# A change to a kernel

A Trainium2 kernel in raw Bass. Each change is traced through the code before it is run; then its result is given, and at the end why.

## The inputs

From the reference program:

~~~python
kernel_name = 'mk_macaron_d1_jaxref_r8_68ff08'
_drawn_inputs = setup_inputs
def setup_inputs(seed: int=0):
    np.random.seed(seed)
    _w = jnp.asarray
    def _L0_attn_setup():
        import jax, jax.numpy as jnp
        import numpy as np
        D_MODEL = 128
        N_HEADS = 16
        D_K = D_MODEL // N_HEADS
        THETA = 10000.0
        def _rope(x, pos):
            half = D_K // 2
            inv_freq = THETA ** (-jnp.arange(0, half, dtype=jnp.float32) * 2.0 / D_K)
            ang = pos[:, None].astype(jnp.float32) * inv_freq[None, :]
            cos, sin = (jnp.cos(ang), jnp.sin(ang))
            x1, x2 = (x[..., 0::2], x[..., 1::2])
            r1 = x1 * cos - x2 * sin
            r2 = x1 * sin + x2 * cos
            out = jnp.stack([r1, r2], axis=-1).reshape(x.shape)
            return out
        key = jax.random.key(seed)
        ks = jax.random.split(key, 5)
        b, s = (4, 256)
        sc = 1.0 / np.sqrt(D_MODEL)
        return {'x': jax.random.normal(ks[0], (b, s, D_MODEL), dtype=jnp.float32), 'Wq': jax.random.normal(ks[1], (D_MODEL, D_MODEL), dtype=jnp.float32) * sc, 'Wk': jax.random.normal(ks[2], (D_MODEL, D_MODEL), dtype=jnp.float32) * sc, 'Wv': jax.random.normal(ks[3], (D_MODEL, D_MODEL), dtype=jnp.float32) * sc, 'Wo': jax.random.normal(ks[4], (D_MODEL, D_MODEL), dtype=jnp.float32) * sc}
    _L0_attn_in = _L0_attn_setup()
    def _L0_ffn_setup():
        import jax, jax.numpy as jnp
        import numpy as np
        B, S, D, F, E = (4, 256, 128, 512, 8)
        LN_EPS = 1e-05
        key = jax.random.key(seed)
        ks = jax.random.split(key, 6)
        sc = 0.02
        return {'x': jax.random.normal(ks[0], (B, S, D), dtype=jnp.float32), 'Wr': jax.random.normal(ks[1], (D, E), dtype=jnp.float32) * sc, 'br': jnp.zeros((E,), jnp.float32), 'ln_g': jnp.ones((D,), jnp.float32), 'ln_b': jnp.zeros((D,), jnp.float32), 'W1': jax.random.normal(ks[2], (E, D, F), dtype=jnp.float32) * sc, 'b1': jnp.zeros((E, F), jnp.float32), 'W2': jax.random.normal(ks[3], (E, F, D), dtype=jnp.float32) * sc, 'b2': jnp.zeros((E, D), jnp.float32)}
    _L0_ffn_in = _L0_ffn_setup()
    _d = {'L0_attn_x': _L0_attn_in['x'], 'L0_attn_Wq': _L0_attn_in['Wq'], 'L0_attn_Wk': _L0_attn_in['Wk'], 'L0_attn_Wv': _L0_attn_in['Wv'], 'L0_attn_Wo': _L0_attn_in['Wo'], 'L0_ffn_Wr': _L0_ffn_in['Wr'], 'L0_ffn_br': _L0_ffn_in['br'], 'L0_ffn_ln_g': _L0_ffn_in['ln_g'], 'L0_ffn_ln_b': _L0_ffn_in['ln_b'], 'L0_ffn_W1': _L0_ffn_in['W1'], 'L0_ffn_b1': _L0_ffn_in['b1'], 'L0_ffn_W2': _L0_ffn_in['W2'], 'L0_ffn_b2': _L0_ffn_in['b2']}
    _x0 = _d['L0_attn_x']
    _d['L0_attn_x'] = jax.random.normal(jax.random.fold_in(jax.random.key(seed), 1), (4, 1024, 128), dtype=_x0.dtype)
    del _x0
    return _d
def setup_inputs(seed=0):
    import zlib
    import numpy as np
    out = dict(_drawn_inputs(seed))
    spreads = {'L0_ffn_br': (0.0, 0.381),
     'L0_ffn_ln_g': (1.0, 0.6),
     'L0_ffn_ln_b': (0.0, 0.8),
     'L0_ffn_b1': (0.0, 0.8),
     'L0_ffn_b2': (0.0, 0.452)}
    factors = {'L0_ffn_Wr': 2.753, 'L0_ffn_W1': 4.869, 'L0_ffn_W2': 3.81}
    for name, (base, spread) in spreads.items():
        noise = np.random.default_rng([zlib.crc32(name.encode()), seed]).standard_normal(out[name].shape)
        drawn = base * np.exp(spread * noise) if base else spread * noise
        out[name] = jnp.asarray(drawn.astype(out[name].dtype))
    for name, factor in factors.items():
        out[name] = (out[name] * factor).astype(out[name].dtype)
    return out
~~~

## The kernel

This version passes the check below. Parts that the changes do not touch are left out, as marked.

~~~python
from contextlib import ExitStack, contextmanager
import numpy as np
import concourse.bass as bass
from concourse import mybir
F32 = mybir.dt.float32
BF16 = mybir.dt.bfloat16
U32 = mybir.dt.uint32
I32 = mybir.dt.int32
U16 = mybir.dt.uint16
ALU = mybir.AluOpType
ACT = mybir.ActivationFunctionType
AX = mybir.AxisListType
B, S, D = 4, 1024, 128
H, DK = 16, 8
E, F = 8, 512
P = 128
NT = B * S // P
TB = S // P
FB = F // P
NS = NT + E - 1
EPS = 1e-5
SCALE = DK ** -0.5
NEG = -1e30
LOWEST = -3e38
QH = 4
NST = B * H // QH
RW = QH * DK
KINDS = 3
PR = KINDS * KINDS * DK
MR = KINDS
CH = 512
# ... lines 32 to 38 stand in the diff
WARM = (30, 16, 20, 11)
FILL = ((6, 14), 20, 1)
GATHER_AHEAD = 11
RING = 3
FIRST_ROOT = float(0x5f3759df)
CONST = {}
_at = 0
for _name, _width in (("ident", P), ("ramp", E), ("tri", E * E), ("partition", 1), ("place0", 1), ("item8", NS),
                      ("mask", P), ("cos", S), ("sin", S)):
    CONST[_name] = (_at, _at + _width)
    _at += _width
CONST_W = _at
HEAD_W = CONST["mask"][0]
TABLE = {}
_at = 0
for _name, _width in (("before", P), ("slot", P * TB), ("tile", NT * NT), ("column", NT),
                      ("earlier", 2 * (NT + 1) * E)):
    TABLE[_name] = (_at, _at + _width)
    _at += _width
TABLE_W = _at
def tables16():
    t = np.zeros((P, TABLE_W), np.float32)
# ... lines 61 to 64 left out
    put("slot", np.repeat(i, TB))
# ... lines 66 to 74 left out
def constants():
# ... lines 76 to 84 left out
    put("item8", np.arange(NS) - E)
# ... lines 86 to 88 left out
    angle = np.arange(S, dtype=np.float32)[None, :] * freq[:, None].astype(np.float32)
    row = (i % DK) // 2
    put("cos", np.cos(angle)[row])
    put("sin", np.sin(angle)[row] * np.where(i % 2 == 0, -1.0, 1.0)[:, None])
# ... lines 93 to 99 left out
def wait(eng, sem, value):
    if isinstance(value, int) and value <= 0:
        return
    eng.wait_ge(sem, value)
class Chain:
    def __init__(self, eng, sem):
        self.eng, self.sem, self.n = eng, sem, 0
    def __call__(self, ins):
        self.then(ins)
        self.join()
    def then(self, ins):
        self.n += 1
        ins.then_inc(self.sem, 1)
    def join(self):
        self.eng.wait_ge(self.sem, self.n)
class Kept:
    pass
def build(nc, x, Wp, Wr, br, ln, Wb1, W2, b2, const, tables, out):
    ctx = ExitStack()
    with ctx:
        def sb(name, shape, dt=F32):
            return ctx.enter_context(nc.sbuf_tensor(name, shape, dt))
        n = Kept()
        n.x, n.Wp, n.Wr, n.br, n.ln, n.Wb1, n.W2, n.b2, n.const, n.tables16 = (
            x, Wp, Wr, br, ln, Wb1, W2, b2, const, tables)
        n.tok = sb("tok", [P, NT, TW])
        n.cst = sb("cst", [P, CONST_W])
        n.identb = sb("identb", [P, P], BF16)
        n.centre = sb("centre", [P, P])
        n.wrc = sb("wrc", [P, E])
        n.onesb = sb("onesb", [P, P], BF16)
        n.wall = sb("wall", [P, 6 * D + 2 * E])
        n.wproj = [n.wall[:, i * D + (i == 5) * E:(i + 1) * D + (i == 5) * E] for i in range(6)]
        n.values_and_router = n.wall[:, 4 * D:5 * D + E]
        n.out_and_router = n.wall[:, 5 * D + E:6 * D + 2 * E]
        n.early = sb("early", [P, NT, E])
        n.wr = sb("wr", [P, E])
        n.gb = sb("gb", [P, 2])
        n.brb = sb("brb", [P, E])
# ... lines 139 to 145 stand in the diff
        n.qs = [sb("qs0", [PR + MR, QH * S], BF16)]
        n.vs = [sb(f"vs{i}", [P, TB, QH, 32]) for i in range(RING)]
        def c(name, rows=P):
# ... lines 149 to 156 stand in the diff
        n.table_loaded, n.router_loaded, n.weights_loaded = sem("table_loaded"), sem("router_loaded"), sem("weights_loaded")
        n.ring_init, n.first_stack_loaded = sem("ring_init"), sem("first_stack_loaded")
        n.ones_made, n.ident_loaded, n.centre_made, n.router_turned, n.router_centred = (sem(k) for k in (
            "ones_made", "ident_loaded", "centre_made", "router_turned", "router_centred"))
        n.c = c
        with nc.Block() as block:
            n.scattered = ffn(nc, n, block, 0, n.x_dram)
            attend(nc, n, block)
        with nc.Block() as block:
            ffn(nc, n, block, 1, out.rearrange("b s d -> (b s) d"))
def load_x(eng, n, b):
    eng.dma_start(n.tok[:, b * TB:(b + 1) * TB, 0:D],
                  n.x[b].rearrange("(n p) d -> p n d", p=P)).then_inc(n.x_loaded[b], 16)
LOADS = 7
def load_weights(sp, n):
    for b in range(B):
        sp.wait_ge(n.x_loaded[b], 16)
    for there, source in ((n.w1[:, :, :], n.Wb1), (n.w2[:, :, 0:FB * D], n.W2),
                          (n.w2[:, :, FB * D:], n.b2.partition_broadcast(P)),
                          (n.cst[:, HEAD_W:], n.const[:, HEAD_W:]),
                          (n.wall[:, 0:5 * D], n.Wp[:, 0:5, :].rearrange("p m d -> p (m d)")),
                          (n.wproj[5], n.Wp[:, 5, :]), (n.shared[:, 0, :], n.Wp[:, 6, :])):
        sp.dma_start(there, source).then_inc(n.weights_loaded, 16)
def first_block_pool(nc, pool, n):
    link = Chain(pool, n.ring_init)
# ... lines 182 to 189 left out
def ffn(nc, n, block, r, target):
    G = NT // CB
    with ExitStack() as ctx:
        def sb(name, shape, dt=F32):
            return ctx.enter_context(nc.sbuf_tensor(f"f{r}_{name}", shape, dt))
        def sem(name):
            return ctx.enter_context(nc.semaphore(f"f{r}_{name}"))
# ... lines 197 to 200 left out
        total, spread = sb("total", [P, NT]), sb("spread", [P, NT])
        shift, root, corr = (sb(k, [P, 2, NT]) for k in ("shift", "root", "corr"))
# ... lines 203 to 209 left out
        first, bound, tri = sb("first", [P, E]), sb("bound", [P, E]), sb("tri", [P, E, E])
# ... lines 211 to 213 left out
        upto, uptop = sb("upto", [P, NS, E]), sb("uptop", [P, NS, E])
        expert1, tile9, place_of, expert1p, mine = (sb(k, [P, NS]) for k in (
            "expert1", "tile9", "place_of", "expert1p", "mine"))
        item_expert, item_tile, item_ring = (sb(k, [1, NS], I32) for k in ("item_expert", "item_tile", "item_ring"))
        table = sb("table", [P, TABLE_W], BF16)
        spare = n.vals[:, :, :, :].rearrange("p s j w -> p (s j w)").bitcast(BF16)
        slot_is = spare[:, 0:NT * P].rearrange("p (q k t) -> p q k t", k=P, t=TB)
# ... lines 221 to 224 left out
        row = n.tok
# ... lines 226 to 230 left out
        def fixed(name, **dims):
            part = table[:, TABLE[name][0]:TABLE[name][1]]
            return part.rearrange("p (a b) -> p a b", **dims) if dims else part
        wide_ps = [psum(f"wide{i}") for i in range(2)]
        half_ps = [psum(f"half{i}") for i in range(2)]
        rank_ps, number_ps, logit_ps, spare_ps = psum("rank"), psum("number"), psum("logit"), psum("spare")
        psL = logit_ps[:, 0:NT * E].rearrange("p (n e) -> p n e", e=E)
        psR = rank_ps[:, 0:NT * E].rearrange("p (n e) -> p n e", e=E)
        psC = logit_ps[:, NT * E:(NT + 1) * E]
        psK = number_ps[:, 0:2 * P]
        psN = number_ps[:, 2 * P:2 * P + 2 * NT]
        psW = spare_ps[:, 0:P]
        psG = spare_ps[:, 2 * P:2 * P + E]
        psH = [(wide_ps[i], (logit_ps, spare_ps)[i]) for i in range(2)]
        psX = [half_ps[i][:, 0:P] for i in range(2)]
        psY = [k[:, 0:D] for k in (rank_ps, number_ps)]
        chain, turned, turned_copied, logits_done = (sem(k) for k in ("chain", "turned", "turned_copied", "logits_done"))
        multiplied, added = (sem(k) for k in ("multiplied", "added")) if r == 1 else (None, None)
        chosen, shifted, exp_done, counted, count_copied, ranks_done, rows_ready, rows_stored = (sem(k) for k in (
            "chosen", "shifted", "exp_done", "counted", "count_copied", "ranks_done", "rows_ready", "rows_stored"))
        table_read, tiles_found, low_made, slots_found, numbers_done, numbers_ready, experts_known = (
# ... lines 252 to 258 stand in the diff
        turns = [(n.tok, g, logits_done, CB * (g + 1)) for g in range(G)]
        if r == 1:
            turns = [(n.shared, g, multiplied, g + 1) for g in range(G)]
        WIDE = D + E
        attended = [[k[:, 0:2 * WIDE].rearrange("p (j c) -> p j c", c=WIDE) for k in (half_ps[i], (rank_ps, number_ps)[i])]
                    for i in range(2)]
        turn_of = {(source is n.shared, g): u for u, (source, g, _, _) in enumerate(turns)}
        def item(i):
            return 0 <= i < NS
        def tile_there(t):
            return 0 <= t < NT
        def hidden_at(i, f):
            return psH[i % 2][2 * f // FB][:, f * P:(f + 1) * P]
        def run(step):
            for i in range(-2, NS + 3):
                step(i)
        def values(engine, table, i, top, known):
            if i % VALUES == 0:
                last = min(i + VALUES, NS)
                _, loaded_ = nc.values_load_multi_w_load_instructions(
                    table[0:1, i:last], engines=[engine], min_val=0, max_val=top,
                    skip_runtime_bounds_check_because="counts of at most E, and tiles cut off at NT - 1")
                known.update(zip(range(i, last), loaded_))
        @block.vector
        def _(dve):
            link = Chain(dve, chain)
            if r == 0:
                nc.vector.memset(n.onesb[:, :], 1.0).then_inc(n.ones_made, 1)
                dve.wait_ge(n.ones_made, 1)
                dve.wait_ge(n.ident_loaded, 16)
                nc.vector.scalar_tensor_tensor(n.centre[:, :], n.onesb[:, :], -1.0 / D, n.c("ident"),
                                               ALU.mult, ALU.add).then_inc(n.centre_made, 1)
            def statistics():
                for t in range(NT):
                    g = t // CB
                    if r == 0 and t % TB == 0:
                        dve.wait_ge(n.x_loaded[t // TB], 16)
                    if r == 1 and t % CB == 0:
                        dve.wait_ge(multiplied, g + 1)
                        for i in range(2):
                            there_, both = slice(t + 2 * i, t + 2 * i + 2), attended[g % 2][i]
                            nc.vector.tensor_tensor(logit[:, there_, :], n.early[:, there_, :], both[:, :, D:], ALU.add)
                            x = n.tok[:, there_, 0:D]
# ... lines 302 to 311 stand in the diff
                link.then(nc.vector.tensor_tensor(var, sq_even, sq_odd, ALU.add))
                link(nc.vector.tensor_tensor(sm, even, odd, ALU.add))
                link(nc.vector.scalar_tensor_tensor(diff, diff, 0.25, diff, ALU.mult, ALU.mult))
                link(nc.vector.scalar_tensor_tensor(var, var, 1.0 / D, diff, ALU.mult, ALU.add))
                link.then(nc.vector.tensor_scalar(shift[:, 0, :], var, EPS, None, ALU.add))
                link(nc.vector.tensor_scalar(shift[:, 1, :], var, 1.0 + EPS, EPS * EPS, ALU.mult, ALU.add))
                link(nc.vector.tensor_scalar(ro.bitcast(I32), sh.bitcast(I32), 1, None, ALU.logical_shift_right))
                link(nc.vector.tensor_scalar(ro.bitcast(I32), ro.bitcast(I32), -1.0, FIRST_ROOT, ALU.mult, ALU.add))
                for _ in range(3):
                    link(nc.vector.scalar_tensor_tensor(co, ro, -0.5, ro, ALU.mult, ALU.mult))
                    link(nc.vector.tensor_tensor(co, co, sh, ALU.mult))
                    link(nc.vector.scalar_tensor_tensor(ro, co, 1.5, ro, ALU.add, ALU.mult))
            def choose():
                lg, ot, tp, pk = logit[:, :, :], other[:, :, :], top[:, :], pick[:, :]
                all_ = [P, NT, E]
                topb = tp.unsqueeze(2).to_broadcast(all_)
                rampb = n.c("ramp").unsqueeze(1).to_broadcast(all_)
                if r == 0:
                    dve.wait_ge(logits_done, NT)
                link(nc.vector.tensor_tensor(lg, psL if r == 0 else lg, root[:, 0, :].unsqueeze(2).to_broadcast(all_), ALU.mult))
                link(nc.vector.tensor_tensor(lg, lg, n.brb[:, :].unsqueeze(1).to_broadcast(all_), ALU.add))
                link(nc.vector.reduce_max(tp, lg, AX.X))
                link.then(nc.vector.tensor_tensor(ot, lg, topb, ALU.is_equal))
                nc.vector.tensor_tensor(lg, lg, topb, ALU.subtract).then_inc(shifted, 1)
                link.join()
# ... lines 337 to 343 left out
                nc.vector.tensor_scalar(n.tok[:, :, SCALE_AT], root[:, 1, :], 1.0, None, ALU.mult).then_inc(rows_ready, 1)
                nc.vector.scalar_tensor_tensor(n.tok[:, :, OFFSET_AT], total[:, :], -0.5, root[:, 1, :],
                                               ALU.mult, ALU.mult).then_inc(rows_ready, 1)
                nc.vector.tensor_scalar(n.tok[:, :, HALF_GATE], tp, 0.5, None, ALU.mult).then_inc(rows_ready, 1)
            def positions():
# ... lines 349 to 364 left out
                for q in range(NT // TB):
                    nc.vector.tensor_tensor(slot_is[:, q, :, :],
                                            slot[:, q * TB:(q + 1) * TB].unsqueeze(1).to_broadcast([P, P, TB]),
                                            fixed("slot", a=P, b=TB), ALU.is_equal).then_inc(slots_found, 1)
# ... lines 369 to 373 left out
                each_item = [P, NS, E]
# ... lines 375 to 408 left out
            def normalise(t):
                if tile_there(t):
                    dve.wait_ge(loaded[t % LR], 16 * (t // LR + 1))
                    wait(dve, x_turned, t - 1)
                    nc.vector.tensor_scalar(xn[t % 2][:, :], row[:, t, 0:D], row[:, t, SCALE_AT:SCALE_AT + 1],
                                            row[:, t, OFFSET_AT:OFFSET_AT + 1], ALU.mult, ALU.add).then_inc(x_normed, 1)
# ... lines 415 to 417 left out
                    wait(dve, y_done, i - 1)
                    for f in range(FB // 2):
                        last = nc.vector.tensor_scalar(hidT[i % 2][:, f * P:(f + 1) * P], hidden_at(i, f),
                                                       w1s[i % 4][:, F + f:F + f + 1], 0.0, ALU.add, ALU.max)
                    last.then_inc(h_low, 1)
            def weigh(i):
                if item(i):
                    dve.wait_ge(y_done, i + 1)
                    nc.vector.tensor_tensor(yb[i % 2][:, :], psY[i % 2],
                                            n.w2[:, ds(expert[i], 1), FB * D:].rearrange("p a d -> p (a d)"),
                                            ALU.add).then_inc(y_biased, 1)
            def own_gate(i):
                if item(i):
                    nc.vector.tensor_tensor(gate[:, i % 2:i % 2 + 1],
                                            row[:, ds(tile_of[i], 1), HALF_GATE:HALF_GATE + 1].rearrange("p a d -> p (a d)"),
                                            mine[:, i:i + 1], ALU.mult).then_inc(gated, 1)
            def add_x(i):
                if item(i):
                    dve.wait_ge(y_biased, i + 1)
                    dve.wait_ge(gated, i + 1)
                    wait(dve, y_ready, i)
# ... lines 439 to 444 stand in the diff
                    values(mybir.EngineType.DVE, item_tile, i, NT - 1, tile_of)
                low_hidden(i)
# ... lines 447 to 452 stand in the diff
        def _(pe):
            def turn(after, g):
                u = turn_of[after, g]
                wait(pe, turned_copied, u - 1)
                for j in range(CB):
                    last = nc.tensor.transpose(wide_ps[u % 2][:, j * P:(j + 1) * P],
                                               (n.shared if after else n.tok)[:, g * CB + j, 0:D], n.c("ident"))
                last.then_inc(turned, 1)
            def project(g):
                u = turn_of[True, g]
                pe.wait_ge(turned_copied, u + 1)
                wait(pe, added, g - 1)
                for j in range(CB):
                    last = nc.tensor.matmul(attended[g % 2][j // 2][:, j % 2, :], xT[u % XT][:, j * P:(j + 1) * P],
                                            n.out_and_router, start=True, stop=True)
                last.then_inc(multiplied, 1)
            def router(g):
                u = turn_of[False, g]
                pe.wait_ge(turned_copied, u + 1)
                for j in range(CB):
                    nc.tensor.matmul(psL[:, g * CB + j, :], xT[u % XT][:, j * P:(j + 1) * P], n.wrc[:, :],
                                     start=True, stop=True).then_inc(logits_done, 1)
            if r == 0:
# ... lines 476 to 480 left out
                for g in range(G):
                    pe.wait_ge(n.x_loaded[g // NCH], 16)
                    turn(False, g)
# ... lines 484 to 488 left out
            else:
                turn(True, 0)
                turn(True, 1)
                for g in range(G):
                    project(g)
                    if g + 2 < G:
                        turn(True, g + 2)
# ... lines 496 to 504 left out
            nc.tensor.matmul(psR2, fixed("before"), choice, start=True, stop=False)
# ... lines 506 to 516 left out
            for t in range(NT):
                pe.wait_ge(slots_found, t // TB + 1)
                last = nc.tensor.matmul(psN, slot_is[:, t // TB, :, t % TB],
# ... lines 520 to 526 left out
            def turn_x(t):
                if tile_there(t):
# ... lines 529 to 560 left out
        def _(act):
# ... lines 562 to 589 left out
            def x_copy(t):
                if tile_there(t):
                    act.wait_ge(x_turned, t + 1)
                    wait(act, h_done, t - XR + LATE + 1)
# ... lines 594 to 602 left out
                    last.then_inc(h_high, 1)
            def first_weights(i):
                if item(i):
                    values(mybir.EngineType.Activation, item_expert, i, E - 1, expert)
                    wait(act, h_done, i - 3)
                    wait(act, h_low, i - 3)
                    nc.scalar.activation(w1s[i % 4][:, :], n.w1[:, ds(expert[i], 1), :], ACT.Copy).then_inc(w1_ready, 1)
            def step(i):
                x_copy(i + 1)
                high_hidden(i)
                first_weights(i + 2)
            run(step)
        @block.sync
        def _(sp):
            if r == 0:
                sp.dma_start(n.cst[:, 0:P], n.const[:, 0:P]).then_inc(n.ident_loaded, 16)
                for b in (0, 2):
                    load_x(sp, n, b)
                sp.dma_start(n.cst[:, P:HEAD_W], n.const[:, P:HEAD_W]).then_inc(n.table_loaded, 16)
            sp.dma_start(table[:, :].bitcast(U16), n.tables16).then_inc(table_read, 16)
            if r == 0:
                load_weights(sp, n)
# ... lines 625 to 631 stand in the diff
                first_block_pool(nc, pool, n)
            pool.wait_ge(numbers_ready, 1)
            pool.wait_ge(rows_stored, 16 * B)
            def gather(t):
# ... lines 636 to 653 stand in the diff
                back(i - LATE - 1)
            if r == 1:
                pool.wait_ge(rows_written, 16 * NT)
        return rows_written
STACK_DMAS = 2 * KINDS - 1 + KINDS * NCH
PART_ROWS = KINDS * DK
def stack_parts(n, s, q, k):
    for c in range(KINDS):
        for first, last, at in ((c, KINDS, 0), (0, c, KINDS - c)):
            if first < last:
                here = c * PART_ROWS + at * DK
                yield (k[here:here + (last - first) * DK, :],
                       n.k_dram[first * DK:last * DK, ds(s * QH, QH), :].rearrange("d h t -> d (h t)"))
        for ch in range(NCH):
            yield (q[c * PART_ROWS:(c + 1) * PART_ROWS, ch * QH * CH:(ch + 1) * QH * CH],
                   n.q_dram[:, ch, ds(s * QH, QH), :].rearrange("d h t -> d (h t)"))
def load_stacks(sp, n, s, q, k, loaded):
    for there, source in stack_parts(n, s, q, k):
        sp.dma_start(there, source).then_inc(loaded, 16)
def attend(nc, n, block):
    with ExitStack() as ctx:
        n.prob = ctx.enter_context(nc.sbuf_tensor("prob", [P, RING, QH, CH], F32))
# ... lines 676 to 682 left out
        n.mask_row = ctx.enter_context(nc.sbuf_tensor("mask_row", [P, S], BF16))
        project(nc, n, ctx, block)
        attention(nc, n, ctx, block)
NC8 = B * NCH
def project(nc, n, ctx, block):
    QB = H // QH
    def sb(name, shape, dt=F32):
        return ctx.enter_context(nc.sbuf_tensor(f"p_{name}", shape, dt))
    def sem(name):
        return ctx.enter_context(nc.semaphore(f"p_{name}"))
    total, spread, root, corr, offset = (sb(k, [P, NT]) for k in ("total", "spread", "root", "corr", "offset"))
    an = [sb(f"an{i}", [P, CB, D]) for i in range(2)]
    anT = [sb(f"anT{i}", [P, CH]) for i in range(2)]
    n.outT = anT[0]
    rot, tmp, rest = ([[n.prob[:, m, 2 * i + k, :] for k in range(2)] for i in range(2)] for m in range(3))
    part = [[sb(f"part{i}{k}", [P, KINDS, CH], BF16) for k in range(2)] for i in range(2)]
    psA, psV = n.psST[0], n.psST[1:3]
    WIDE = D + E
    pairs = [psV[i][:, 0:2 * WIDE].rearrange("p (j c) -> p j c", c=WIDE) for i in range(2)]
    psP = [[n.psS[i][:, m * CH:(m + 1) * CH] for m in range(2)] for i in range(2)]
    chain, scales_ready, normed, turned, v_done = (
        sem(k) for k in ("chain", "scales_ready", "normed", "turned", "v_done"))
    proj_done, summed, hi_done, rest_done, mid_done = (
        [sem(f"{k}{i}") for i in range(2)] for k in ("proj_done", "summed", "hi_done", "rest_done", "mid_done"))
    rotated, lo_done, turned_copied, v_copied = n.rotated, n.lo_done, n.turned_copied, n.v_copied
    x_back = [sem(f"x_back{b}") for b in range(B)]
    split_stored = n.split_stored
    GROUPS = ((0, 1), (1, B))
    EARLY, STACK_SHARE = 3, 3
# ... lines 712 to 726 stand in the diff
            link.then(nc.vector.scalar_tensor_tensor(co, co, 0.25, co, ALU.mult, ALU.mult))
            link(nc.vector.tensor_scalar(sp, sp, 1.0 / D, EPS, ALU.mult, ALU.add))
            link(nc.vector.tensor_tensor(sp, sp, co, ALU.add))
            link(nc.vector.tensor_scalar(ro.bitcast(I32), sp.bitcast(I32), 1, None, ALU.logical_shift_right))
            link(nc.vector.tensor_scalar(ro.bitcast(I32), ro.bitcast(I32), -1.0, FIRST_ROOT, ALU.mult, ALU.add))
            for _ in range(3):
                link(nc.vector.scalar_tensor_tensor(co, ro, -0.5, ro, ALU.mult, ALU.mult))
                link(nc.vector.tensor_tensor(co, co, sp, ALU.mult))
                link(nc.vector.scalar_tensor_tensor(ro, co, 1.5, ro, ALU.add, ALU.mult))
            nc.vector.scalar_tensor_tensor(offset[:, sl], sm, -0.5, ro, ALU.mult, ALU.mult).then_inc(scales_ready, 1)
        def rotate(g, k):
            for i in range(2):
                dve.wait_ge(proj_done[i], g + 1)
                wait(dve, rest_done[i], g - 1)
                nc.vector.tensor_tensor(rot[i][k], psP[i][0], n.c("cos")[:, k * CH:(k + 1) * CH], ALU.mult)
                nc.vector.tensor_tensor(tmp[i][k], psP[i][1], n.c("sin")[:, k * CH:(k + 1) * CH],
                                        ALU.mult).then_inc(rotated[i], 1)
        def subtract_hi(g, k):
            for i in range(2):
                dve.wait_ge(hi_done[i], g + 1)
                wait(dve, lo_done[i], g - 1)
                nc.vector.tensor_tensor(rest[i][k], rot[i][k], part[i][k][:, 0, :],
                                        ALU.subtract).then_inc(rest_done[i], 1)
        def subtract_mid(g, k):
            dve.wait_ge(mid_done[0], g + 1)
# ... lines 752 to 758 stand in the diff
            if g >= 2:
                subtract_mid(g - 2, g % 2)
            if g >= 1:
                subtract_hi(g - 1, (g - 1) % 2)
        link(nc.vector.tensor_tensor(total[:, :], spread[:, :], root[:, :], ALU.mult))
        dve.wait_ge(v_copied, NC8)
        link(nc.vector.tensor_tensor(n.early[:, :, :], n.early[:, :, :],
                                     total[:, :].unsqueeze(2).to_broadcast([P, NT, E]), ALU.mult))
    @block.tensor
    def _(pe):
        def turn(g, k):
            pe.wait_ge(normed, g + 1)
            wait(pe, turned_copied, g)
            for j in range(CB):
                last = nc.tensor.transpose(psA[:, j * P:(j + 1) * P], an[k][:, j, :], n.c("ident"))
            last.then_inc(turned, 1)
        def products(g, k):
            pe.wait_ge(turned_copied, g + 1)
            if g == 0:
                pe.wait_ge(n.router_centred, 2)
            for i in range(2):
                wait(pe, rotated[i], g)
                for m in range(2):
                    last = nc.tensor.matmul(psP[i][m], n.wproj[2 * i + m], anT[k][:, :],
                                            start=True, stop=True)
                last.then_inc(proj_done[i], 1)
            wait(pe, v_copied, g)
            for j in range(CB):
                last = nc.tensor.matmul(psV[j // 2][:, j % 2 * WIDE:(j % 2 + 1) * WIDE], anT[k][:, j * P:(j + 1) * P],
                                        n.values_and_router, start=True, stop=True)
            last.then_inc(v_done, 1)
# ... lines 790 to 801 stand in the diff
            act.wait_ge(scales_ready, 1 if g < NCH else 2)
            wait(act, turned, g - 1)
            for j in range(CB):
                t = g * CB + j
                last = nc.scalar.activation(an[k][:, j, :], n.tok[:, t, 0:D], ACT.Identity, bias=offset[:, t:t + 1],
                                            scale=root[:, t:t + 1])
            last.then_inc(normed, 1)
        def copy_turned(g, k):
            act.wait_ge(turned, g + 1)
            wait(act, v_done, g - 1)
            nc.scalar.activation(anT[k][:, :], psA[:, :], ACT.Copy).then_inc(turned_copied, 1)
        def values(g, k):
            act.wait_ge(v_done, g + 1)
            for i in range(2):
                j = k * CB + 2 * i
                nc.scalar.activation(n.vals[:, (g - k) * 2:(g - k) * 2 + QB, j:j + 2, :],
                                     pairs[i][:, :, 0:D].rearrange("p j (q r) -> p q j r", q=QB), ACT.Copy)
                last = nc.scalar.activation(n.early[:, g * CB + 2 * i:g * CB + 2 * i + 2, :], pairs[i][:, :, D:], ACT.Copy)
            last.then_inc(v_copied, 1)
        def hi(g, k):
            for i in range(2):
                act.wait_ge(summed[i], g + 1)
# ... lines 824 to 835 left out
        for g in range(NC8):
            if g + 2 < NC8:
# ... lines 838 to 841 left out
            if g + 3 < NC8:
                normalise(g + 3, (g + 1) % 2)
            hi(g, g % 2)
        mid(NC8 - 1, 1)
    @block.gpsimd
    def _(pool):
# ... lines 848 to 850 left out
                nc.gpsimd.tensor_tensor(rot[i][k], rot[i][k], tmp[i][k], ALU.add).then_inc(summed[i], 1)
        def subtract_hi(g, k):
            for i in range(2):
                pool.wait_ge(hi_done[i], g + 1)
                pool.wait_ge(lo_done[i], g - 1)
                nc.gpsimd.tensor_tensor(rest[i][k], rot[i][k], part[i][k][:, 0, :],
                                        ALU.subtract).then_inc(rest_done[i], 1)
        def subtract_mid(g, k, i):
            pool.wait_ge(mid_done[i], g + 1)
            nc.gpsimd.tensor_tensor(part[i][k][:, 2, :], rest[i][k], part[i][k][:, 1, :],
                                    ALU.subtract).then_inc(lo_done[i], 1)
        nc.gpsimd.memset(n.mask_row[:, 0:S - P], 0.0).then_inc(n.mask_made, 1)
        nc.gpsimd.tensor_copy(n.mask_row[:, S - P:], n.c("mask")).then_inc(n.mask_made, 1)
        for g in range(NC8):
            add_pairs(g, g % 2)
            if g >= 1:
                subtract_mid(g - 1, (g - 1) % 2, 1)
        subtract_mid(NC8 - 2, 0, 0)
        subtract_hi(NC8 - 1, 1)
        for i in range(2):
            subtract_mid(NC8 - 1, 1, i)
    @block.sync
# ... lines 873 to 879 stand in the diff
            for i in range(2):
                sp.wait_ge(lo_done[i], g + 1)
                for m in range(KINDS):
                    rows = slice(m * DK, (m + 1) * DK)
                    if i == 0:
                        there = n.q_dram[rows, k, heads, :]
                    else:
                        there = n.k_dram[rows, heads, k * CH:(k + 1) * CH]
                    sp.dma_start(there.rearrange("d h t -> h d t"), part[i][k][:, m, :]).then_inc(split_stored[i][k], 16)
        for g in range(EARLY):
            keep(g, g % 2)
        for i in range(2):
            sp.wait_ge(split_stored[i][1], 16 * KINDS)
        left = list(stack_parts(n, 0, n.qs[0], n.ks[0]))
        for g in range(EARLY, NC8):
            for there, source in left[:STACK_SHARE]:
                sp.dma_start(there, source).then_inc(n.first_stack_loaded, 16)
            left = left[STACK_SHARE:]
            keep(g, g % 2)
def attention(nc, n, ctx, block):
    units = []
    for ch in range(NCH):
# ... lines 902 to 911 left out
    tiles += [((h,), i) for i in (CB, TB - 1, CB + 1, TB - 2) for h in range(QH)]
# ... lines 913 to 917 left out
    def plan(first, last, whole=False):
        found, tile = [], 0
        att = sum((QH + WEIGH_COST) * w for _, _, _, w in units[:OPEN]) if first and not whole else 0
        def spread():
# ... lines 922 to 928 left out
        for u in range(UN):
            if first and not whole and u == OPEN:
                for v in range(OPEN - LAG, OPEN):
                    found.append(("weigh", v, 0))
                    att += WEIGH_COST * units[v][3]
                    spread()
            w = units[u][3]
            for h in range(0 if first and u < OPEN and not whole else QH):
# ... lines 937 to 945 left out
                spread()
# ... lines 947 to 950 left out
        spread()
# ... lines 952 to 980 left out
    def sb(name, shape, dt=F32):
        return ctx.enter_context(nc.sbuf_tensor(f"a_{name}", shape, dt))
    def psum(name, width):
        return ctx.enter_context(nc.psum_tensor(f"a_{name}", [P, width], F32))
    def sem(name):
        return ctx.enter_context(nc.semaphore(f"a_{name}"))
    qs = n.qs + [sb(f"qs{i}", [PR + MR, QH * S], BF16) for i in range(1, RING)]
# ... lines 988 to 990 left out
    rowmax = sb("rowmax", [P, QH, TB])
    mask_row = n.mask_row
    masked_scores = [n.c("cos").bitcast(BF16)[:, i * S:(i + 1) * S] for i in range(2)]
# ... lines 994 to 1003 left out
    (cleared, v_ready, scored, use_done, use_read, exp_done, masked, pv_done, out_copied, split_done,
     maxT_ready, split_chain, out_read) = (sem(k) for k in (
         "cleared", "v_ready", "scored", "use_done", "use_read", "exp_done", "masked", "pv_done",
         "out_copied", "split_done", "maxT_ready", "split_chain", "out_read"))
    stack_loaded = [n.first_stack_loaded] + [sem(f"stack_loaded{i}") for i in range(1, RING)]
    max_loaded = [sem(f"max_loaded{i}") for i in range(2)]
# ... lines 1010 to 1020 left out
    def _(sp):
        def load(s, r):
            wait(sp, scored, (s - RING + 1) * SC)
            load_stacks(sp, n, s, qs[r], ks[r], stack_loaded[r])
        def load_max(s, r, half):
            sp.wait_ge(maxT_ready, 2 * s + half + 1)
            sp.dma_start(max_rows(r, half), maxT[half][:, :]).then_inc(max_loaded[half], 16)
        def stage(s, r, turn, first, last):
# ... lines 1029 to 1038 left out
        for i in range(2):
            for k in range(2):
                sp.wait_ge(n.split_stored[i][k], 16 * KINDS * NC8 // 2)
        run(stage)
    @block.tensor
    def _(pe):
        def use(index):
            wait(pe, use_read, index - 1)
        def tile(r, turn, t, index, ps):
            heads, i = tiles[t]
            if t == 0:
                pe.wait_ge(stack_loaded[r], (turn + 1) * 16 * STACK_DMAS)
            use(index)
            width = (i + 1) * P
            for a, h in enumerate(heads):
                lhs = qs[r][0:PR, q_col(h, i * P):q_col(h, i * P) + P]
                for c0 in range(0, width, CH):
                    w = min(CH, width - c0)
                    last = nc.tensor.matmul(ps[:, a * CH + c0:a * CH + c0 + w], lhs,
                                            ks[r][0:PR, h * S + c0:h * S + c0 + w], start=True, stop=True)
# ... lines 1059 to 1069 left out
        def score(s, r, u, h):
# ... lines 1071 to 1081 left out
            nc.tensor.matmul(score_buffer(s, m)[:, 0:w], ks[r][:, h * S + j * P:h * S + (j + 1) * P],
# ... lines 1083 to 1097 left out
        def stage(s, r, turn, first, last):
            b, parity = base(s, first), base(0, True) % 2 if first else PARITY
            k = 0
            for what, arg, arg2 in plan(first, last):
# ... lines 1102 to 1111 left out
                if what == "tile":
                    tile((r + 1) % RING, turn + (r + 1) // RING, arg, b + k, ps)
# ... lines 1114 to 1118 left out
        pe.wait_ge(n.turned_copied, NC8)
        warm_up(nc, pe, n, psST[0][:, 0:P], FILL[1])
        for i in range(2):
            pe.wait_ge(n.rotated[i], NC8)
        pe.wait_ge(n.v_copied, NC8)
# ... lines 1124 to 1144 left out
    def _(act):
# ... lines 1146 to 1156 left out
        def stage(s, r, turn, first, last):
# ... lines 1158 to 1163 left out
        for i in range(2):
            act.wait_ge(n.lo_done[i], NC8)
# ... lines 1166 to 1168 left out
    def _(dve):
# ... lines 1170 to 1172 left out
        def reduce(s, t, index, ps):
# ... lines 1174 to 1179 left out
            for a, h in enumerate(heads):
                last = nc.vector.tensor_tensor_reduce(
                    out=out[:, a * CH:a * CH + width], in0=ps[:, a * CH:a * CH + width], in1=mask_row[:, S - width:],
# ... lines 1183 to 1191 left out
        def normalise(s, ch, index, ps):
# ... lines 1193 to 1196 left out
            nc.vector.tensor_tensor(
                n.shared[:, ds((s // QB) * TB + ch * CB, CB), ds((s % QB) * RW, RW)]
# ... lines 1199 to 1208 left out
        def stage(s, r, turn, first, last):
# ... lines 1210 to 1218 left out
    def _(pool):
# ... lines 1220 to 1250 left out
        def stage(s, r, turn, first, last):
# ... lines 1252 to 1261 left out
        pool.wait_ge(n.v_copied, NC8)
# ... lines 1263 to 1269 left out
_OUT = (B, S, D)
def kernel(**inputs):
# ... lines 1272 to 1289 left out
    args = {k: nc.dram_tensor(f"in_{k}", a.shape, mybir.dt.from_np(a.dtype), kind="ExternalInput").ap()
            for k, a in arrays.items()}
    out = nc.dram_tensor("out_x", _OUT, F32, kind="ExternalOutput").ap()
# ... lines 1293 to 1295 left out
~~~

## The check

Each version is built for the chip and then run in the instruction-level simulator with its race detector on. The run must end, and the outputs must be finite and agree with the reference within bounds. A version can fail by a data race, a semaphore race, a deadlock, NaN or inf, wrong values, a read of memory that it has not written, or a refusal by the build. The simulator fills memory that was never written with NaN and refuses most reads of bytes that still belong to an earlier tile. The race detector takes semaphore waits and drains, with what follows from them, as order. Queue order serves between TensorE's matmuls and transposes, except in the row-tile case below; on another engine it does not order a compute instruction's write after an earlier compute instruction's read, whatever the distance. It also counts as data races, when nothing orders them, two engines on one PSUM bank and 32-partition quadrant, reads included; two matmuls from different row tiles of one tiling mode into one bank and quadrant; and two Pool instructions in which different Q7 cores both read or both write the same 16 partitions, the cores being counted from each operand's start partition. A wait on an engine's compute instruction covers its earlier compute instructions. Most reads of SBUF or PSUM bytes last written under another tensor's name are refused, padding included.

## Change 1, to the kernel above

~~~diff
--- before.py
+++ after.py
@@ -32,7 +32,9 @@
 NCH = S // CH
 CB = CH // P
 SCALE_AT, OFFSET_AT, HALF_GATE = D, D + 1, D + 2
-TW = D + 3
+SW = D + 3
+STATS = 6
+TW = D + STATS
 W1W, W2W = F + FB, FB * D + D
 LR, XR, VALUES = 12, 16, 4
 LATE = E - 1
@@ -139,7 +141,6 @@
         n.w1 = sb("w1", [P, E, W1W])
         n.w2 = sb("w2", [P, E, W2W])
         n.mean = sb("mean", [P, NT])
-        n.stats = sb("stats", [P, NT, 6])
         n.shared = sb("shared", [P, NT, D])
         n.vals = sb("vals", [P, NST, TB, RW])
         n.ks = [sb(f"ks{i}", [PR + MR, QH * S], BF16) for i in range(RING)]
@@ -149,8 +150,8 @@
             return n.cst[0:rows, CONST[name][0]:CONST[name][1]]
         n.q_dram = nc.dram_tensor("q_split", (KINDS * DK, NCH, B * H, CH), BF16, kind="Internal").ap()
         n.k_dram = nc.dram_tensor("k_split", (KINDS * DK, B * H, S), BF16, kind="Internal").ap()
-        n.rows_dram = [nc.dram_tensor(f"rows{r}", (B * S, TW), F32, kind="Internal").ap() for r in range(2)]
-        n.x_dram = nc.dram_tensor("x_after_first", (B * S, D), F32, kind="Internal").ap()
+        n.rows_dram = [nc.dram_tensor(f"rows{r}", (B * S, SW), F32, kind="Internal").ap() for r in range(2)]
+        n.x_dram = nc.dram_tensor("x_after_first", (B * S, TW), F32, kind="Internal").ap()
         def sem(name):
             return ctx.enter_context(nc.semaphore(name))
         n.x_loaded = [sem(f"x_loaded{b}") for b in range(B)]
@@ -252,7 +253,7 @@
             sem(k) for k in ("table_read", "tiles_found", "low_made", "slots_found", "numbers_done", "numbers_ready",
                              "experts_known"))
         loaded = [sem(f"loaded{i}") for i in range(LR)]
-        rows_written = sem("rows_written")
+        rows_written, stats_kept = sem("rows_written"), sem("stats_kept")
         x_normed, x_turned, x_ready, w1_ready, h_done, h_low, h_high, y_done, y_biased, gated, y_ready = (
             sem(k) for k in ("x_normed", "x_turned", "x_ready", "w1_ready", "h_done", "h_low",
                              "h_high", "y_done", "y_biased", "gated", "y_ready"))
@@ -302,10 +303,10 @@
                             last_ = nc.vector.tensor_tensor(x, x, both[:, :, 0:D], ALU.add)
                         last_.then_inc(added, 1)
                         dve.wait_ge(added, g + 1)
-                    link.then(nc.vector.bn_stats(n.stats[:, t, :], n.tok[:, t, 0:D]))
+                    link.then(nc.vector.bn_stats(n.tok[:, t, D:], n.tok[:, t, 0:D]))
                 link.join()
             def scales():
-                even, odd, sq_even, sq_odd = (n.stats[:, :, k] for k in (1, 4, 2, 5))
+                even, odd, sq_even, sq_odd = (n.tok[:, :, D + k] for k in (1, 4, 2, 5))
                 sm, var, diff = total[:, :], spread[:, :], corr[:, 0, :]
                 sh, ro, co = shift[:, :, :], root[:, :, :], corr[:, :, :]
                 link.then(nc.vector.tensor_tensor(diff, even, odd, ALU.subtract))
@@ -439,6 +440,11 @@
                     x = row[:, ds(tile_of[i], 1), 0:D].rearrange("p a d -> p (a d)")
                     nc.vector.scalar_tensor_tensor(x, yb[i % 2][:, :], gate[:, i % 2:i % 2 + 1], x,
                                                    ALU.mult, ALU.add).then_inc(y_ready, 1)
+            def keep_stats(t):
+                if tile_there(t):
+                    dve.wait_ge(y_ready, t + LATE + 1)
+                    dve.wait_ge(gated, t + LATE + 1)
+                    nc.vector.bn_stats(row[:, t, D:D + STATS], row[:, t, 0:D]).then_inc(stats_kept, 1)
             def step(i):
                 if item(i):
                     values(mybir.EngineType.DVE, item_expert, i, E - 1, expert)
@@ -447,6 +453,8 @@
                 weigh(i - 1)
                 normalise(i + 2)
                 add_x(i - 1)
+                if r == 0:
+                    keep_stats(i - 1 - LATE)
                 own_gate(i)
             run(step)
         @block.tensor
@@ -625,7 +633,7 @@
             sp.wait_ge(rows_ready, 3)
             for b in range(B):
                 sp.dma_start(n.rows_dram[r].rearrange("(p n) d -> p n d", p=P)[:, b * TB:(b + 1) * TB, :],
-                             n.tok[:, b * TB:(b + 1) * TB, :]).then_inc(rows_stored, 16)
+                             n.tok[:, b * TB:(b + 1) * TB, 0:SW]).then_inc(rows_stored, 16)
         @block.gpsimd
         def _(pool):
             if r == 0:
@@ -636,18 +644,21 @@
                 if tile_there(t):
                     wait(pool, x_normed, t - LR + 1)
                     pool.indirect_dma_start(
-                        out=row[:, t, :], out_offset=None, in_=n.rows_dram[r][:, :],
+                        out=row[:, t, 0:SW], out_offset=None, in_=n.rows_dram[r][:, :],
                         in_offset=bass.IndirectOffsetOnAxis(ap=there_number[:, t:t + 1],
                                                             axis=0)).then_inc(loaded[t % LR], 16)
             def back(t):
                 if tile_there(t):
                     if r == 1 and t == 0:
                         pool.wait_ge(numbers_ready, 2)
-                    pool.wait_ge(y_ready, min(t + LATE, NS - 1) + 1)
+                    if r == 0:
+                        pool.wait_ge(stats_kept, t + 1)
+                    else:
+                        pool.wait_ge(y_ready, min(t + LATE, NS - 1) + 1)
                     pool.indirect_dma_start(
                         out=target, out_offset=bass.IndirectOffsetOnAxis(
                             ap=number[:, t:t + 1], axis=0),
-                        in_=row[:, t, 0:D], in_offset=None, bounds_check=B * S - 1,
+                        in_=row[:, t, 0:TW if r == 0 else D], in_offset=None, bounds_check=B * S - 1,
                         oob_is_err=False).then_inc(rows_written, 16)
             for i in range(-GATHER_AHEAD, NS + 1):
                 gather(i + GATHER_AHEAD)
@@ -712,15 +723,9 @@
     @block.vector
     def _(dve):
         link = Chain(dve, chain)
-        def measure(first, last):
-            for b in range(first, last):
-                dve.wait_ge(x_back[b], 16)
-                for t in range(b * TB, (b + 1) * TB):
-                    link.then(nc.vector.bn_stats(n.stats[:, t, :], n.tok[:, t, 0:D]))
-            link.join()
         def scales(first, last):
             sl = slice(first * TB, last * TB)
-            sm, sp, ro, co, st = total[:, sl], spread[:, sl], root[:, sl], corr[:, sl], n.stats[:, sl, :]
+            sm, sp, ro, co, st = total[:, sl], spread[:, sl], root[:, sl], corr[:, sl], n.tok[:, sl, D:]
             link.then(nc.vector.tensor_tensor(co, st[:, :, 1], st[:, :, 4], ALU.subtract))
             link.then(nc.vector.tensor_tensor(sp, st[:, :, 2], st[:, :, 5], ALU.add))
             link(nc.vector.tensor_tensor(sm, st[:, :, 1], st[:, :, 4], ALU.add))
@@ -752,7 +757,8 @@
             nc.vector.tensor_tensor(part[0][k][:, 2, :], rest[0][k], part[0][k][:, 1, :],
                                     ALU.subtract).then_inc(lo_done[0], 1)
         for first, last in GROUPS:
-            measure(first, last)
+            for b in range(first, last):
+                dve.wait_ge(x_back[b], 16)
             scales(first, last)
         for g in range(NC8):
             rotate(g, g % 2)
@@ -790,12 +796,14 @@
         warm_up(nc, pe, n, n.psST[2][:, 0:P], WARM[2])
         pe.wait_ge(n.weights_loaded, 16 * LOADS)
         nc.tensor.matmul(psP[1][1][:, 0:E], n.shared[:, 0, :], n.wrc[:, :], start=True, stop=True).then_inc(n.router_turned, 1)
-        turn(0, 0)
-        turn(1, 1)
-        for g in range(NC8):
+        for g in range(2):
+            turn(g, g)
+            products(g, g)
+        turn(2, 0)
+        for g in range(2, NC8):
+            if g + 1 < NC8:
+                turn(g + 1, (g + 1) % 2)
             products(g, g % 2)
-            if g + 2 < NC8:
-                turn(g + 2, g % 2)
     @block.scalar
     def _(act):
         def normalise(g, k):
@@ -873,7 +881,7 @@
     def _(sp):
         sp.wait_ge(n.scattered, 16 * NT)
         for b in range(B):
-            sp.dma_start(n.tok[:, b * TB:(b + 1) * TB, 0:D],
+            sp.dma_start(n.tok[:, b * TB:(b + 1) * TB, :],
                          n.x_dram.rearrange("(p n) d -> p n d", p=P)[:, b * TB:(b + 1) * TB, :]).then_inc(x_back[b], 16)
         def keep(g, k):
             heads = slice((g - k) * (H // 2), (g - k) * (H // 2) + H)
~~~

### Trace

1. The hunks in order.
- Constants: `SW = D + 3` = 131, `STATS = 6`, `TW` = 134.
- `n.stats` is dropped, and `n.tok` gets three more columns per tile.
- `rows_dram` keeps width 131, while `x_dram` goes from 128 to 134.
- Semaphore `stats_kept` is new.
- `bn_stats` now writes `n.tok[:, t, D:]`, and the ffn `scales` reads columns `D + k`.
- `keep_stats` is added on Vector for r = 0.
- Row store and gather use `0:SW`. `back` waits on `stats_kept` and sends 134 columns when r = 0.
- In `project`, `measure` is removed, `scales` reads `n.tok[:, sl, D:]`, and the x_back waits move.
- The TensorE sequence of `turn` and `products` is rearranged.
- The x_back load brings all 134 columns.

2. Space. `tok` goes from 32·131·4 = 16768 to 32·134·4 = 17152 bytes. The removed `stats` held 32·6·4 = 768. The net is 384 bytes fewer per partition, so SBUF closes.

3. Do the ffn statistics survive until read? `bn_stats` fills columns 128..133 for each t, then `link.join()`. `scales` reads 129, 132, 130 and 133, with each stage joined through `chain`. Only later does `choose` overwrite 128, 129 and 130 with scale, offset and half gate. Several joins lie between, and a wait on a Vector instruction covers earlier ones, so the reads are over. In r = 0 the x loads write only `0:D`. In r = 1 the columns that x_back loaded are rewritten in the second Block.

4. Row store and gather. The store writes 131 columns into a 131-wide tensor, after `rows_ready` 3. The gather writes `0:SW` after `rows_stored` 64. Columns 131..133 keep old statistics until `keep_stats` rewrites them. No unwritten byte is read.

5. Can `keep_stats` overwrite a gate or scale still in use? At step i it handles t = i - 8. It waits `y_ready >= i`, given by `add_x(i - 1)` just before, and `gated >= i`, given by `own_gate(i - 1)` in the previous step. First trip: i = 8, t = 0, both need 8. Middle: i = 20, t = 12, both need 20. Last: i = 39, t = 31, both need 39 = NS, reached by item 38. `normalise(t)` read scale and offset long before, and the `y_ready` wait covers it. `run` goes to i = 41, so every tile is kept: `stats_kept` ends at 32.

6. Are all items of tile t finished then? The old `back` waited `y_ready >= min(t + LATE, NS - 1) + 1`, which is t + 8 for t up to 31. The new statistic waits for the same value. `back(t)` waits `stats_kept >= t + 1`, which also covers x. The scatter sends 134 columns to a 134-wide target, so the row stride matches.

7. The x_back load. Sync waits `n.scattered` 16·32, then loads 134 columns. Vector waits x_back[0] before `scales(0, 1)`, and x_back[1..3] before `scales(1, 4)`. `measure` took its join with it, but its data now arrives by DMA under those waits. ScalarE's `normalise` waits `scales_ready`, which follows them. Six statistics per tile have the old layout.

8. The TensorE order. Before: turn 0, turn 1, products 0, turn 2, products 1, turn 3, products 2. After: turn 0, products 0, turn 1, products 1, turn 2, turn 3, products 2, turn 4, products 3. From turn 3 on the order is unchanged; turns 1 and 2 each move behind one `products`. Semaphores only count, and the values still match: `turned` grows in g order.

9. Buffers under the new order. `turn(g)` waits `turned_copied >= g` before writing psA, and `products(g)` waits `turned_copied >= g + 1` before reading anT. Overwriting anT is held by `wait(act, v_done, g - 1)`. No data hazard opens, so the remaining question is whether each wait can be met.

10. What does `products(1)` need? It needs `turned_copied >= 2`, `rotated[i] >= 1`, and `wait(pe, v_copied, 1)`. The last is incremented only by ScalarE's `values(0)`. So turn 2 now sits behind `values(0)`, where it formerly needed only `normed` 3 and `turned_copied` 2.

11. Where is `values(0)` on ScalarE? The loop prints `for g in range(NC8):` followed at once by `if g + 2 < NC8:`, with four lines left out, then `if g + 3 < NC8: normalise(g + 3, ...)` and `hi(g, g % 2)`. Eight groups must each get `values`, while a body guarded by `g + 2 < NC8` runs only six times, so `values(g)` is not inside it. The ScalarE work indexed by g + 2 that fits the guard is `copy_turned(g + 2, g % 2)`: `normalise` has its own guard of g + 3, and `hi` and `mid` run at g and below. Its wait `v_done >= g + 1` also fits that place. The four hidden lines then fit this copy, `values(g)`, and a guarded `mid(g - 1)`. The body itself is not printed, so this order is an inference.

12. First trip with that order. ScalarE at g = 0 enters `copy_turned(2, 0)` and waits `turned >= 3`. TensorE has done turn 0, products 0, turn 1, so `turned` = 2. It reaches `products(1)`: its projections can go once Vector's `rotated` reaches 1, then it halts at `v_copied >= 1`, now 0. `values(0)` stands behind `copy_turned(2)` on the same in-order ScalarE queue. `turn(2)`, the only source of `turned` = 3, stands behind `products(1)` on TensorE. Neither moves. In the old order `turn(2)` preceded `products(1)` and the cycle did not exist.

13. The router wait. `products(0)` waits `router_centred >= 2`, and its producer is not printed. It now also gates turn 1. If that producer followed `copy_turned(1)` it would close a second cycle; this stays unresolved.

14. Weighing. The riskiest new access, the statistics written over scale and gate, closes on the `gated` and `y_ready` waits, and the widths agree. No race or wrong statistic was found. The TensorE rearrangement makes `turn(2)` depend on `v_copied` 1, and the loop's visible shape puts that increment behind the copy needing `turned` 3. That cycle would stop every schedule. The forecast is a deadlock in the projection; the doubt rests on the unprinted ScalarE lines.

Verdict before the run: it deadlocks (chance of passing: 17 in 100).

### Result

The version deadlocked.

~~~text
DeadlockException: Deadlock detected!
simulate(): machine quiescent with 35 timeline(s) still parked — deadlock:
  core 0 I-5109: parked on SemWait { wait: SyncWait { sync_type: semaphore, id: 178, ant_name: Some("p_hi_done0"), wait_mode: sem_ge_imm, wait_value: Some(1), wait_reg: None }, receive_overhead_ns: 7 }
  core 0 I-5255: parked on SemWait { wait: SyncWait { sync_type: semaphore, id: 163, ant_name: Some("p_v_copied"), wait_mode: sem_ge_imm, wait_value: Some(1), wait_reg: None }, receive_overhead_ns: 29 }
  core 0 I-5392: parked on SemWait { wait: SyncWait { sync_type: semaphore, id: 172, ant_name: Some("p_turned"), wait_mode: sem_ge_imm, wait_value: Some(3), wait_reg: None }, receive_overhead_ns: 4 }
  core 0 I-5568: parked on SemWait { wait: SyncWait { sync_type: semaphore, id: 183, ant_name: Some("p_mid_done1"), wait_mode: sem_ge_imm, wait_value: Some(1), wait_reg: None }, receive_overhead_ns: 35 }
[cut]
~~~

## Trying a fix

Steps 10 to 12 found this cycle: I-5255 waits `p_v_copied` 1 and I-5392 waits `p_turned` 3. The moved `turn(2, 0)` sets it off. A repair must issue `turn(2, 0)` before `products(1, 1)`; the early `products(0, 0)` can stay. The message is cut.

~~~diff
--- before.py
+++ after.py
@@ -797,9 +797,8 @@
         pe.wait_ge(n.weights_loaded, 16 * LOADS)
         nc.tensor.matmul(psP[1][1][:, 0:E], n.shared[:, 0, :], n.wrc[:, :], start=True, stop=True).then_inc(n.router_turned, 1)
-        for g in range(2):
-            turn(g, g)
-            products(g, g)
-        turn(2, 0)
-        for g in range(2, NC8):
+        turn(0, 0)
+        products(0, 0)
+        turn(1, 1)
+        for g in range(1, NC8):
             if g + 1 < NC8:
                 turn(g + 1, (g + 1) % 2)
~~~

TensorE now issues turn 0, products 0, turn 1, turn 2, products 1, turn 3, products 2. `turned` reaches 3 without `v_copied`, so the ScalarE copy can pass and `values(0)` can follow. All eight turns and products remain. The run already passed the `router_centred` wait of `products(0, 0)` before turn 1. The remaining risk is a race or wrong statistics hidden by the deadlock; the waits on `gated`, `y_ready` and `stats_kept` make that unlikely. Chance of passing: 88 in 100.

The patched version passed the check.

The patched version passed, so the cycle is cured, with the statistics change and the early `products(0, 0)` kept; only the place of `turn(2, 0)` behind `products(1, 1)` is given up. No run tested the hunks alone, and none was on a chip. The try says a repair "must issue `turn(2, 0)` before `products(1, 1)`"; raising `v_copied` before the copy on ScalarE would also serve, though its loop is partly left out.

## Why change 1 failed

The deciding rule comes from the code's waits plus in-order issue: a wait cannot be met when its increment stands behind another wait that needs an instruction queued after the first. The Trainium skill's TensorE page has matmuls in program order and ScalarE as strict FIFO. Before the change, `turn(2)` was issued ahead of `products(1)`, and that order protected these lines. The same cycle would hang a chip (not run).

The trace in hindsight. The forecast was right, and by the true cause; step 12 decided it. Step 10 is false in one phrase: `turn(2)` "formerly needed only `normed` 3 and `turned_copied` 2". Those are its own waits, but the old order also put it behind `products(0)`, and so behind `router_centred` 2. Step 11 inferred the ScalarE order from left-out lines; the deadlock message bears out that the copy precedes `values(0)` and `hi(0)`. The place of `mid` remains a guess. Step 13's doubt is settled: TensorE had already passed `products(0)` when it stopped, and the patched version, which passed, also keeps `turn(1, 1)` behind it. The patched version keeps the statistics changes of steps 3 to 7.

To carry over. When a producer on an in-order engine is moved behind an instruction that waits on another engine, check whether that engine's queue holds the awaited increment behind a wait for the moved producer.
